# A change to a kernel

A Trainium2 kernel in Tile for eight cores. Each change is traced through the code before it is run; then its result is given, and at the end why.

## The inputs

From the reference program:

~~~python
kernel_name = 'mk_xattn_ffn_d1_seqx_r8_694b48'
~~~

The reference program's inputs, by name, type and shape, before any split over the cores:

~~~text
x: bfloat16 [8, 256, 128]
ctx_2048: bfloat16 [8, 512, 256]
L0_xattn_w_qkv: bfloat16 [384, 128]
L0_xattn_w_proj: bfloat16 [128, 128]
L0_xattn_b_proj: bfloat16 [128]
L0_ffn_conf_w: bfloat16 [8, 128]
L0_ffn_conf_b: bfloat16 [8]
L0_ffn_gate_w: bfloat16 [8, 512, 128]
L0_ffn_up_w: bfloat16 [8, 512, 128]
L0_ffn_down_w: bfloat16 [8, 128, 512]
L0_ffn_wealth: bfloat16 [8]
~~~

## The kernel

This version passes the check below.

~~~python
from concourse import mybir
from concourse.masks import make_identity
F32 = mybir.dt.float32
BF = mybir.dt.bfloat16
ACT = mybir.ActivationFunctionType
ALU = mybir.AluOpType
AX = mybir.AxisListType
GROUPS = [list(range(8))]
def input_shard_spec():
    d = ("core_a", "core_b", "hbm")
    return {
        "x": (d, None, None),
        "ctx_2048": (d, None, None),
        "L0_ffn_gate_w": (d, None, None),
        "L0_ffn_up_w": (d, None, None),
        "L0_ffn_down_w": (d, None, None),
    }
def kernel(tc, ins, outs):
    nc = tc.nc
    out = outs[0]
    x, ctx = ins["x"], ins["ctx_2048"]
    with (
        tc.sbuf_pool(name="const", bufs=1) as cp,
        tc.sbuf_pool(name="work", bufs=3) as wp,
        tc.sbuf_pool(name="pexp", bufs=4) as pp,
        tc.psum_pool(name="psS", bufs=2) as psS,
        tc.psum_pool(name="psA", bufs=2) as psA,
    ):
        x_sb = cp.tile([128, 2, 128], BF, name="x_sb")
        nc.sync.dma_start(out=x_sb[:], in_=x[0].rearrange("(t p) c -> p t c", p=128))
        wq_sb = cp.tile([128, 3, 128], BF, name="wq_sb")
        nc.scalar.dma_start(out=wq_sb[:], in_=ins["L0_xattn_w_qkv"][:, :].rearrange("(t p) c -> p t c", p=128))
        ctx_sb = cp.tile([128, 4, 256], BF, name="ctx_sb")
        nc.sync.dma_start(out=ctx_sb[:], in_=ctx[0].rearrange("(t p) c -> p t c", p=128))
        gw_sb = cp.tile([128, 4, 128], BF, name="gw_sb")
        uw_sb = cp.tile([128, 4, 128], BF, name="uw_sb")
        dw_sb = cp.tile([128, 512], BF, name="dw_sb")
        nc.sync.dma_start(out=gw_sb[:], in_=ins["L0_ffn_gate_w"][0].rearrange("(t p) c -> p t c", p=128))
        nc.scalar.dma_start(out=uw_sb[:], in_=ins["L0_ffn_up_w"][0].rearrange("(t p) c -> p t c", p=128))
        nc.sync.dma_start(out=dw_sb[:], in_=ins["L0_ffn_down_w"][0])
        wp_sb = cp.tile([128, 128], BF, name="wp_sb")
        nc.scalar.dma_start(out=wp_sb[:], in_=ins["L0_xattn_w_proj"][:, :])
        cw_sb = cp.tile([8, 128], BF, name="cw_sb")
        nc.sync.dma_start(out=cw_sb[:], in_=ins["L0_ffn_conf_w"][:, :])
        bp_sb = cp.tile([128, 128], BF, name="bp_sb")
        nc.sync.dma_start(out=bp_sb[:], in_=ins["L0_xattn_b_proj"][:].partition_broadcast(128))
        cb_sb = cp.tile([128, 8], BF, name="cb_sb")
        nc.sync.dma_start(out=cb_sb[:], in_=ins["L0_ffn_conf_b"][:].partition_broadcast(128))
        we_sb = cp.tile([128, 8], BF, name="we_sb")
        nc.sync.dma_start(out=we_sb[:], in_=ins["L0_ffn_wealth"][:].partition_broadcast(128))
        ident = cp.tile([128, 128], BF, name="ident")
        make_identity(nc, ident[:])
        neghalf = cp.tile([128, 2], F32, name="neghalf")
        nc.gpsimd.memset(neghalf[:], -0.5)
        maskf = cp.tile([128, 16, 128], BF, name="maskf")
        msk = cp.tile([128, 16], F32, name="msk")
        nc.vector.tensor_reduce(out=msk[:], in_=ident[:].rearrange("p (h d) -> p h d", d=8), axis=AX.X, op=ALU.add)
        nc.vector.tensor_copy(out=maskf[:], in_=msk[:].unsqueeze(2).to_broadcast([128, 16, 128]))
        vx = cp.tile([128, 6, 16, 9], BF, name="vx")
        nc.gpsimd.memset(vx[:], 1.0)
        iota8 = cp.tile([128, 8], F32, name="iota8")
        nc.gpsimd.iota(iota8[:], pattern=[[1, 8]], base=0, channel_multiplier=0, allow_small_or_imprecise_dtypes=True)
        nc.gpsimd.tensor_copy(out=vx[:, 0:4, :, 0:8], in_=ctx_sb[:, :, 128:256].rearrange("p t (h d) -> p t h d", d=8))
        def layernorm(src, dst, ntile, tag):
            st = wp.tile([128, ntile, 6], F32, name="st", tag="st" + tag)
            mv = wp.tile([128, ntile, 2], F32, name="mv", tag="mv" + tag)
            for t in range(ntile):
                nc.vector.bn_stats(out=st[:, t, :], in_=src[:, t, :])
            for t in range(ntile):
                nc.vector.bn_aggr(out=mv[:, t, :], in_=st[:, t, :])
            ve = wp.tile([128, ntile], F32, name="ve", tag="ve" + tag)
            nc.gpsimd.tensor_scalar(out=ve[:], in0=mv[:, :, 1], scalar1=1e-5, scalar2=None, op0=ALU.add)
            rs = wp.tile([128, ntile], F32, name="rs", tag="rs" + tag)
            nc.gpsimd.tensor_tensor(out=rs[:], in0=ve[:], in1=neghalf[:, 0:ntile], op=ALU.pow)
            for t in range(ntile):
                nc.vector.tensor_scalar(out=dst[:, t, :], in0=src[:, t, :], scalar1=mv[:, t, 0:1], scalar2=rs[:, t:t + 1], op0=ALU.subtract, op1=ALU.mult)
        xn = cp.tile([128, 2, 128], BF, name="xn")
        layernorm(x_sb, xn, 2, "a")
        wqT = cp.tile([128, 3, 128], BF, name="wqT")
        ps = psA.tile([128, 3, 128], BF, name="pst", tag="a")
        for t in range(3):
            nc.tensor.transpose(ps[:, t, :], wq_sb[:, t, :], ident[:])
        nc.scalar.copy(out=wqT[:], in_=ps[:])
        kT = cp.tile([128, 768], BF, name="kT")
        ps = psA.tile([128, 4, 128], BF, name="pst", tag="a")
        for t in range(4):
            nc.tensor.transpose(ps[:, t, :], ctx_sb[:, t, 0:128], ident[:])
        nc.scalar.copy(out=kT[:, 0:512], in_=ps[:].rearrange("p a b -> p (a b)"))
        xnT = cp.tile([128, 256], BF, name="xnT")
        ps = psA.tile([128, 2, 128], BF, name="pst", tag="a")
        for t in range(2):
            nc.tensor.transpose(ps[:, t, :], xn[:, t, :], ident[:])
        nc.vector.tensor_copy(out=xnT[:], in_=ps[:].rearrange("p a b -> p (a b)"))
        qk = psA.tile([128, 2, 256], F32, name="qk", tag="a")
        nc.tensor.matmul(qk[:, 0, :], wqT[:, 0, :], xnT[:], start=True, stop=True)
        nc.tensor.matmul(qk[:, 1, :], wqT[:, 1, :], xnT[:], start=True, stop=True)
        qT = cp.tile([128, 256], BF, name="qT")
        nc.vector.tensor_copy(out=qT[:], in_=qk[:, 0, :])
        nc.vector.tensor_copy(out=kT[:, 512:768], in_=qk[:, 1, :])
        vs = psA.tile([128, 2, 128], F32, name="vs", tag="a")
        for t in range(2):
            nc.tensor.matmul(vs[:, t, :], xnT[:, t * 128:(t + 1) * 128], wqT[:, 2, :], start=True, stop=True)
        nc.vector.tensor_copy(out=vx[:, 4:6, :, 0:8], in_=vs[:].rearrange("p t (h d) -> p t h d", d=8))
        qblk = cp.tile([128, 2, 16, 128], BF, name="qblk")
        for t in range(2):
            for hq in range(4):
                nc.vector.tensor_tensor(
                    out=qblk[:, t, hq * 4:hq * 4 + 4, :],
                    in0=qT[:, t * 128:(t + 1) * 128].unsqueeze(1).to_broadcast([128, 4, 128]),
                    in1=maskf[:, hq * 4:hq * 4 + 4, :], op=ALU.mult)
        wT = cp.tile([128, 12, 128], BF, name="wT")
        wall = cp.tile([128, 8, 12, 128], BF, name="wall")
        for j, srcw in enumerate((gw_sb, uw_sb, dw_sb)):
            ps = psA.tile([128, 4, 128], BF, name="pst", tag="a")
            for t in range(4):
                s = srcw[:, t, :] if j < 2 else srcw[:, t * 128:(t + 1) * 128]
                nc.tensor.transpose(ps[:, t, :], s, ident[:])
            nc.vector.tensor_copy(out=wT[:, j * 4:j * 4 + 4, :], in_=ps[:])
        with tc.collective(replica_groups=GROUPS, shared_outs=[wall[:]], sems=1) as cc:
            cc.remote_dma_broadcast_einops(
                wall[:].rearrange("p r a b -> p r (a b)"), wT[:].rearrange("p a b -> p (a b)"), remote_sem=cc.sems[0], repeat="R p f -> S p R f")
            cc.wait_inc(cc.sems[0], 16, acquire=[wall[:]])
        wpT = cp.tile([128, 128], BF, name="wpT")
        cwT = cp.tile([128, 8], BF, name="cwT")
        ps = psA.tile([128, 2, 128], BF, name="pst", tag="a")
        nc.tensor.transpose(ps[:, 0, :], wp_sb[:], ident[:])
        nc.tensor.transpose(ps[:, 1, 0:8], cw_sb[:], ident[0:8, 0:8])
        nc.vector.tensor_copy(out=wpT[:], in_=ps[:, 0, :])
        nc.vector.tensor_copy(out=cwT[:], in_=ps[:, 1, 0:8])
        xb = cp.tile([128, 2, 128], F32, name="xb")
        for t in range(2):
            nc.gpsimd.tensor_tensor(out=xb[:, t, :], in0=x_sb[:, t, :], in1=bp_sb[:], op=ALU.add)
        SC = 8 ** -0.5
        x1 = cp.tile([128, 2, 128], F32, name="x1")
        x2 = cp.tile([128, 2, 128], BF, name="x2")
        x2T = cp.tile([128, 256], BF, name="x2T")
        comb = cp.tile([128, 2, 8], F32, name="comb")
        def s_unit(t, j):
            sp = psS.tile([128, 3, 512], F32, name="sp", tag="s")
            for b in range(3):
                u = 3 * j + b
                kt, hq = u // 4, u % 4
                nc.tensor.matmul(sp[:, b, :], kT[:, kt * 128:(kt + 1) * 128],
                                 qblk[:, t, hq * 4:hq * 4 + 4, :].rearrange("p a b -> p (a b)"), start=True, stop=True)
            pe = pp.tile([128, 3, 4, 128], BF, name="pe", tag="pe")
            nc.scalar.activation(out=pe[:].rearrange("p a b c -> p a (b c)"), in_=sp[:], func=ACT.Exp, scale=SC)
            return pe
        def pv_unit(o, pe, j):
            for b in range(3):
                u = 3 * j + b
                kt, hq = u // 4, u % 4
                for hh in range(4):
                    h = hq * 4 + hh
                    nc.tensor.matmul(o[:, h, :], pe[:, b, hh, :], vx[:, kt, h, :],
                                     start=(u == 0 and hh == 0), stop=(kt == 5), skip_group_check=True)
        for t in range(2):
            o = psA.tile([128, 16, 9], F32, name="o", tag="a")
            prev = None
            for j in range(8):
                pe = s_unit(t, j)
                if prev is not None:
                    pv_unit(o, prev, j - 1)
                prev = pe
            pv_unit(o, prev, 7)
            rd = wp.tile([128, 16], F32, name="rd")
            nc.vector.reciprocal(out=rd[:], in_=o[:, :, 8])
            a = wp.tile([128, 16, 8], BF, name="a")
            nc.vector.tensor_tensor(out=a[:], in0=o[:, :, 0:8], in1=rd[:].unsqueeze(2).to_broadcast([128, 16, 8]), op=ALU.mult)
            ps = psA.tile([128, 128], BF, name="pst", tag="a")
            nc.tensor.transpose(ps[:], a[:].rearrange("p h d -> p (h d)"), ident[:])
            aT = wp.tile([128, 128], BF, name="aT")
            nc.vector.tensor_copy(out=aT[:], in_=ps[:])
            pj = psA.tile([128, 128], F32, name="pj", tag="a")
            nc.tensor.matmul(pj[:], aT[:], wpT[:], start=True, stop=True)
            nc.vector.tensor_tensor(out=x1[:, t, :], in0=pj[:], in1=xb[:, t, :], op=ALU.add)
            layernorm(x1[:, t:t + 1, :], x2[:, t:t + 1, :], 1, "b")
            ps = psA.tile([128, 128], BF, name="pst", tag="a")
            nc.tensor.transpose(ps[:], x2[:, t, :], ident[:])
            nc.vector.tensor_copy(out=x2T[:, t * 128:(t + 1) * 128], in_=ps[:])
            lg = psA.tile([128, 8], F32, name="lg", tag="a")
            nc.tensor.matmul(lg[:], x2T[:, t * 128:(t + 1) * 128], cwT[:], start=True, stop=True)
            z = wp.tile([128, 8], F32, name="z")
            nc.vector.tensor_tensor(out=z[:], in0=lg[:], in1=cb_sb[:], op=ALU.add)
            nc.scalar.activation(out=z[:], in_=z[:], func=ACT.Exp, scale=-1.0)
            nc.vector.tensor_scalar(out=z[:], in0=z[:], scalar1=1.0, scalar2=None, op0=ALU.add)
            nc.vector.reciprocal(out=z[:], in_=z[:])
            nc.vector.tensor_tensor(out=z[:], in0=z[:], in1=we_sb[:], op=ALU.mult)
            m8 = wp.tile([128, 8], F32, name="m8")
            i8 = wp.tile([128, 8], mybir.dt.uint32, name="i8")
            nc.vector.max_with_indices(m8[:], i8[:], z[:])
            idf = wp.tile([128, 2], F32, name="idf")
            nc.vector.tensor_copy(out=idf[:], in_=i8[:, 0:2])
            e2 = wp.tile([128, 1], F32, name="e2")
            nc.vector.tensor_tensor(out=e2[:], in0=m8[:, 1:2], in1=m8[:, 0:1], op=ALU.subtract)
            nc.scalar.activation(out=e2[:], in_=e2[:], func=ACT.Exp)
            w12 = wp.tile([128, 2], F32, name="w12")
            nc.vector.tensor_scalar(out=w12[:, 0:1], in0=e2[:], scalar1=1.0, scalar2=None, op0=ALU.add)
            nc.vector.reciprocal(out=w12[:, 0:1], in_=w12[:, 0:1])
            nc.vector.tensor_tensor(out=w12[:, 1:2], in0=e2[:], in1=w12[:, 0:1], op=ALU.mult)
            c0 = wp.tile([128, 8], F32, name="c0")
            nc.vector.tensor_scalar(out=c0[:], in0=iota8[:], scalar1=idf[:, 0:1], scalar2=w12[:, 0:1], op0=ALU.is_equal, op1=ALU.mult)
            c1 = wp.tile([128, 8], F32, name="c1")
            nc.vector.tensor_scalar(out=c1[:], in0=iota8[:], scalar1=idf[:, 1:2], scalar2=w12[:, 1:2], op0=ALU.is_equal, op1=ALU.mult)
            nc.vector.tensor_tensor(out=comb[:, t, :], in0=c0[:], in1=c1[:], op=ALU.add)
        ob = cp.tile([128, 2, 128], BF, name="ob")
        for t in range(2):
            for e in range(8):
                gu = psS.tile([128, 3, 4, 128], F32, name="gu", tag="s")
                for half in range(2):
                    for c in range(4):
                        nc.tensor.matmul(gu[:, half, c, :], wall[:, e, half * 4 + c, :], x2T[:, t * 128:(t + 1) * 128], start=True, stop=True)
                sil = wp.tile([128, 4, 128], BF, name="sil")
                nc.scalar.activation(out=sil[:], in_=gu[:, 0], func=ACT.Silu)
                hh = wp.tile([128, 4, 128], BF, name="hh")
                nc.vector.tensor_tensor(out=hh[:], in0=gu[:, 1], in1=sil[:], op=ALU.mult)
                dn = psA.tile([128, 128], F32, name="dn", tag="a")
                for c in range(4):
                    nc.tensor.matmul(dn[:], hh[:, c, :], wall[:, e, 8 + c, :], start=(c == 0), stop=(c == 3))
                nc.vector.scalar_tensor_tensor(
                    out=(x1 if e < 7 else ob)[:, t, :], in0=dn[:], scalar=comb[:, t, e:e + 1], in1=x1[:, t, :], op0=ALU.mult, op1=ALU.add)
        every = cp.tile([128, 8, 256], BF, name="every")
        with tc.collective(replica_groups=GROUPS, shared_outs=[every[:]], sems=1) as cc:
            cc.remote_dma_broadcast_einops(every[:], ob[:].rearrange("p a b -> p (a b)"), remote_sem=cc.sems[0], repeat="R p f -> S p R f")
            cc.wait_inc(cc.sems[0], 16, acquire=[every[:]])
        nc.sync.dma_start(out=out[:, :, :].rearrange("b (t p) c -> p b t c", p=128), in_=every[:].rearrange("p b (t c) -> p b t c", t=2))
~~~

## The check

Each version is built for the chip and then run in the instruction-level simulator with its race detector on. The run must end, and the outputs must be finite and agree with the reference within bounds. A version can fail by a data race, a semaphore race, a deadlock, NaN or inf, wrong values, a read of memory that it has not written, or a refusal by the build. The simulator fills memory that was never written with NaN and refuses most reads of bytes that still belong to an earlier tile. Tile gives a tile its slot at its first write; tiles of one tag take their slots in the order in which the code first writes them, while other ready work may be reordered; a deadlock over slots is found when the kernel is built.

## Change 1, to the kernel above

~~~diff
--- before.py
+++ after.py
@@ -19,27 +19,29 @@
     nc = tc.nc
     out = outs[0]
     x, ctx = ins["x"], ins["ctx_2048"]
+    NI = 2
     with (
         tc.sbuf_pool(name="const", bufs=1) as cp,
         tc.sbuf_pool(name="work", bufs=3) as wp,
-        tc.sbuf_pool(name="pexp", bufs=4) as pp,
-        tc.psum_pool(name="psS", bufs=2) as psS,
+        tc.sbuf_pool(name="pexp", bufs=5) as pp,
+        tc.psum_pool(name="psS", bufs=3) as psS,
         tc.psum_pool(name="psA", bufs=2) as psA,
     ):
         x_sb = cp.tile([128, 2, 128], BF, name="x_sb")
-        nc.sync.dma_start(out=x_sb[:], in_=x[0].rearrange("(t p) c -> p t c", p=128))
+        for t in range(2):
+            nc.sync.dma_start(out=x_sb[:, t, :], in_=x[0, t * 128:(t + 1) * 128, :])
         wq_sb = cp.tile([128, 3, 128], BF, name="wq_sb")
         nc.scalar.dma_start(out=wq_sb[:], in_=ins["L0_xattn_w_qkv"][:, :].rearrange("(t p) c -> p t c", p=128))
         ctx_sb = cp.tile([128, 4, 256], BF, name="ctx_sb")
-        nc.sync.dma_start(out=ctx_sb[:], in_=ctx[0].rearrange("(t p) c -> p t c", p=128))
+        nc.scalar.dma_start(out=ctx_sb[:], in_=ctx[0].rearrange("(t p) c -> p t c", p=128))
         gw_sb = cp.tile([128, 4, 128], BF, name="gw_sb")
         uw_sb = cp.tile([128, 4, 128], BF, name="uw_sb")
         dw_sb = cp.tile([128, 512], BF, name="dw_sb")
         nc.sync.dma_start(out=gw_sb[:], in_=ins["L0_ffn_gate_w"][0].rearrange("(t p) c -> p t c", p=128))
-        nc.scalar.dma_start(out=uw_sb[:], in_=ins["L0_ffn_up_w"][0].rearrange("(t p) c -> p t c", p=128))
+        nc.sync.dma_start(out=uw_sb[:], in_=ins["L0_ffn_up_w"][0].rearrange("(t p) c -> p t c", p=128))
         nc.sync.dma_start(out=dw_sb[:], in_=ins["L0_ffn_down_w"][0])
         wp_sb = cp.tile([128, 128], BF, name="wp_sb")
-        nc.scalar.dma_start(out=wp_sb[:], in_=ins["L0_xattn_w_proj"][:, :])
+        nc.sync.dma_start(out=wp_sb[:], in_=ins["L0_xattn_w_proj"][:, :])
         cw_sb = cp.tile([8, 128], BF, name="cw_sb")
         nc.sync.dma_start(out=cw_sb[:], in_=ins["L0_ffn_conf_w"][:, :])
         bp_sb = cp.tile([128, 128], BF, name="bp_sb")
@@ -50,174 +52,258 @@
         nc.sync.dma_start(out=we_sb[:], in_=ins["L0_ffn_wealth"][:].partition_broadcast(128))
         ident = cp.tile([128, 128], BF, name="ident")
         make_identity(nc, ident[:])
-        neghalf = cp.tile([128, 2], F32, name="neghalf")
+        neghalf = cp.tile([128, 1], F32, name="neghalf")
         nc.gpsimd.memset(neghalf[:], -0.5)
         maskf = cp.tile([128, 16, 128], BF, name="maskf")
         msk = cp.tile([128, 16], F32, name="msk")
         nc.vector.tensor_reduce(out=msk[:], in_=ident[:].rearrange("p (h d) -> p h d", d=8), axis=AX.X, op=ALU.add)
         nc.vector.tensor_copy(out=maskf[:], in_=msk[:].unsqueeze(2).to_broadcast([128, 16, 128]))
         vx = cp.tile([128, 6, 16, 9], BF, name="vx")
-        nc.gpsimd.memset(vx[:], 1.0)
+        nc.gpsimd.memset(vx[:, :, :, 8:9], 1.0)
         iota8 = cp.tile([128, 8], F32, name="iota8")
         nc.gpsimd.iota(iota8[:], pattern=[[1, 8]], base=0, channel_multiplier=0, allow_small_or_imprecise_dtypes=True)
-        nc.gpsimd.tensor_copy(out=vx[:, 0:4, :, 0:8], in_=ctx_sb[:, :, 128:256].rearrange("p t (h d) -> p t h d", d=8))
-        def layernorm(src, dst, ntile, tag):
-            st = wp.tile([128, ntile, 6], F32, name="st", tag="st" + tag)
-            mv = wp.tile([128, ntile, 2], F32, name="mv", tag="mv" + tag)
-            for t in range(ntile):
-                nc.vector.bn_stats(out=st[:, t, :], in_=src[:, t, :])
-            for t in range(ntile):
-                nc.vector.bn_aggr(out=mv[:, t, :], in_=st[:, t, :])
-            ve = wp.tile([128, ntile], F32, name="ve", tag="ve" + tag)
-            nc.gpsimd.tensor_scalar(out=ve[:], in0=mv[:, :, 1], scalar1=1e-5, scalar2=None, op0=ALU.add)
-            rs = wp.tile([128, ntile], F32, name="rs", tag="rs" + tag)
-            nc.gpsimd.tensor_tensor(out=rs[:], in0=ve[:], in1=neghalf[:, 0:ntile], op=ALU.pow)
-            for t in range(ntile):
-                nc.vector.tensor_scalar(out=dst[:, t, :], in0=src[:, t, :], scalar1=mv[:, t, 0:1], scalar2=rs[:, t:t + 1], op0=ALU.subtract, op1=ALU.mult)
+        def ln_stats(src, tag):
+            st = wp.tile([128, 6], F32, name="st", tag="st" + tag)
+            mv = wp.tile([128, 2], F32, name="mv", tag="mv" + tag)
+            rs = wp.tile([128, 1], F32, name="rs", tag="rs" + tag)
+            nc.vector.bn_stats(out=st[:], in_=src)
+            nc.vector.bn_aggr(out=mv[:], in_=st[:])
+            nc.vector.tensor_scalar(out=mv[:, 1:2], in0=mv[:, 1:2], scalar1=1e-5, scalar2=None, op0=ALU.add)
+            nc.gpsimd.tensor_tensor(out=rs[:], in0=mv[:, 1:2], in1=neghalf[:], op=ALU.pow)
+            return mv, rs
+        def ln_apply(src, dst, mv, rs):
+            nc.vector.tensor_scalar(out=dst, in0=src, scalar1=mv[:, 0:1], scalar2=rs[:], op0=ALU.subtract, op1=ALU.mult)
         xn = cp.tile([128, 2, 128], BF, name="xn")
-        layernorm(x_sb, xn, 2, "a")
         wqT = cp.tile([128, 3, 128], BF, name="wqT")
-        ps = psA.tile([128, 3, 128], BF, name="pst", tag="a")
+        kT = cp.tile([128, 768], BF, name="kT")
+        xnT = cp.tile([128, 256], BF, name="xnT")
+        qT = cp.tile([128, 256], BF, name="qT")
+        qblk = cp.tile([128, 2, 16, 128], BF, name="qblk")
+        def xn_transpose(t):
+            ps = psA.tile([128, 128], BF, name="pst", tag="a")
+            nc.tensor.transpose(ps[:], xn[:, t, :], ident[:])
+            nc.vector.tensor_copy(out=xnT[:, t * 128:(t + 1) * 128], in_=ps[:])
+        def q_proj(t):
+            qk = psA.tile([128, 128], F32, name="qk", tag="a")
+            nc.tensor.matmul(qk[:], wqT[:, 0, :], xnT[:, t * 128:(t + 1) * 128], start=True, stop=True)
+            nc.vector.tensor_copy(out=qT[:, t * 128:(t + 1) * 128], in_=qk[:])
+        def q_block(t, hq, eng):
+            eng.tensor_tensor(
+                out=qblk[:, t, hq * 4:hq * 4 + 4, :],
+                in0=qT[:, t * 128:(t + 1) * 128].unsqueeze(1).to_broadcast([128, 4, 128]),
+                in1=maskf[:, hq * 4:hq * 4 + 4, :], op=ALU.mult)
+        mv0, rs0 = ln_stats(x_sb[:, 0, :], "a")
+        mv1, rs1 = ln_stats(x_sb[:, 1, :], "a")
+        ln_apply(x_sb[:, 0, :], xn[:, 0, :], mv0, rs0)
+        ps = psS.tile([128, 3, 128], BF, name="pst", tag="s")
         for t in range(3):
             nc.tensor.transpose(ps[:, t, :], wq_sb[:, t, :], ident[:])
         nc.scalar.copy(out=wqT[:], in_=ps[:])
-        kT = cp.tile([128, 768], BF, name="kT")
-        ps = psA.tile([128, 4, 128], BF, name="pst", tag="a")
+        xn_transpose(0)
+        ln_apply(x_sb[:, 1, :], xn[:, 1, :], mv1, rs1)
+        q_proj(0)
+        ps = psS.tile([128, 4, 128], BF, name="pst", tag="s")
         for t in range(4):
             nc.tensor.transpose(ps[:, t, :], ctx_sb[:, t, 0:128], ident[:])
         nc.scalar.copy(out=kT[:, 0:512], in_=ps[:].rearrange("p a b -> p (a b)"))
-        xnT = cp.tile([128, 256], BF, name="xnT")
-        ps = psA.tile([128, 2, 128], BF, name="pst", tag="a")
-        for t in range(2):
-            nc.tensor.transpose(ps[:, t, :], xn[:, t, :], ident[:])
-        nc.vector.tensor_copy(out=xnT[:], in_=ps[:].rearrange("p a b -> p (a b)"))
-        qk = psA.tile([128, 2, 256], F32, name="qk", tag="a")
-        nc.tensor.matmul(qk[:, 0, :], wqT[:, 0, :], xnT[:], start=True, stop=True)
-        nc.tensor.matmul(qk[:, 1, :], wqT[:, 1, :], xnT[:], start=True, stop=True)
-        qT = cp.tile([128, 256], BF, name="qT")
-        nc.vector.tensor_copy(out=qT[:], in_=qk[:, 0, :])
-        nc.vector.tensor_copy(out=kT[:, 512:768], in_=qk[:, 1, :])
-        vs = psA.tile([128, 2, 128], F32, name="vs", tag="a")
-        for t in range(2):
-            nc.tensor.matmul(vs[:, t, :], xnT[:, t * 128:(t + 1) * 128], wqT[:, 2, :], start=True, stop=True)
-        nc.vector.tensor_copy(out=vx[:, 4:6, :, 0:8], in_=vs[:].rearrange("p t (h d) -> p t h d", d=8))
-        qblk = cp.tile([128, 2, 16, 128], BF, name="qblk")
-        for t in range(2):
-            for hq in range(4):
-                nc.vector.tensor_tensor(
-                    out=qblk[:, t, hq * 4:hq * 4 + 4, :],
-                    in0=qT[:, t * 128:(t + 1) * 128].unsqueeze(1).to_broadcast([128, 4, 128]),
-                    in1=maskf[:, hq * 4:hq * 4 + 4, :], op=ALU.mult)
+        for hq in range(4):
+            q_block(0, hq, nc.vector)
+        nc.gpsimd.tensor_copy(out=vx[:, 0:4, :, 0:8], in_=ctx_sb[:, :, 128:256].rearrange("p t (h d) -> p t h d", d=8))
+        SC = 8 ** -0.5
+        x1 = cp.tile([128, 2, 128], F32, name="x1")
+        x2 = cp.tile([128, 2, 128], BF, name="x2")
+        x2T = cp.tile([128, 256], BF, name="x2T")
+        comb = cp.tile([128, 2, 8], F32, name="comb")
+        xb = cp.tile([128, 2, 128], F32, name="xb")
+        ob = cp.tile([128, 2, 128], BF, name="ob")
         wT = cp.tile([128, 12, 128], BF, name="wT")
         wall = cp.tile([128, 8, 12, 128], BF, name="wall")
-        for j, srcw in enumerate((gw_sb, uw_sb, dw_sb)):
+        wpT = cp.tile([128, 128], BF, name="wpT")
+        cwT = cp.tile([128, 8], BF, name="cwT")
+        def s_unit(t, j):
+            sp = psS.tile([128, 2, 512], F32, name="sp", tag="s")
+            for b in range(2):
+                u = 2 * j + b
+                kt, hq = u // 4, u % 4
+                nc.tensor.matmul(sp[:, b, :], kT[:, kt * 128:(kt + 1) * 128],
+                                 qblk[:, t, hq * 4:hq * 4 + 4, :].rearrange("p a b -> p (a b)"), start=True, stop=True)
+            pe = pp.tile([128, 2, 4, 128], BF, name="pe", tag="pe")
+            nc.scalar.activation(out=pe[:].rearrange("p a b c -> p a (b c)"), in_=sp[:], func=ACT.Exp, scale=SC)
+            return pe
+        def pv_unit(o, pe, j):
+            for b in range(2):
+                u = 2 * j + b
+                kt, hq = u // 4, u % 4
+                for hh in range(4):
+                    h = hq * 4 + hh
+                    nc.tensor.matmul(o[:, h, :], pe[:, b, hh, :], vx[:, kt, h, :],
+                                     start=(u == 0 and hh == 0), stop=(kt == 5), skip_group_check=True)
+        def self_kv():
+            xn_transpose(1)
+            qk = psA.tile([128, 256], F32, name="qk", tag="a")
+            nc.tensor.matmul(qk[:], wqT[:, 1, :], xnT[:], start=True, stop=True)
+            nc.vector.tensor_copy(out=kT[:, 512:768], in_=qk[:])
+            vs = psA.tile([128, 2, 128], F32, name="vs", tag="a")
+            for t in range(2):
+                nc.tensor.matmul(vs[:, t, :], xnT[:, t * 128:(t + 1) * 128], wqT[:, 2, :], start=True, stop=True)
+            nc.vector.tensor_copy(out=vx[:, 4:6, :, 0:8], in_=vs[:].rearrange("p t (h d) -> p t h d", d=8))
+        def q_second():
+            q_proj(1)
+            for hq in range(4):
+                q_block(1, hq, nc.vector)
+        def wtrans(j):
+            srcw = (gw_sb, uw_sb, dw_sb)[j]
             ps = psA.tile([128, 4, 128], BF, name="pst", tag="a")
             for t in range(4):
                 s = srcw[:, t, :] if j < 2 else srcw[:, t * 128:(t + 1) * 128]
                 nc.tensor.transpose(ps[:, t, :], s, ident[:])
             nc.vector.tensor_copy(out=wT[:, j * 4:j * 4 + 4, :], in_=ps[:])
-        with tc.collective(replica_groups=GROUPS, shared_outs=[wall[:]], sems=1) as cc:
-            cc.remote_dma_broadcast_einops(
-                wall[:].rearrange("p r a b -> p r (a b)"), wT[:].rearrange("p a b -> p (a b)"), remote_sem=cc.sems[0], repeat="R p f -> S p R f")
-            cc.wait_inc(cc.sems[0], 16, acquire=[wall[:]])
-        wpT = cp.tile([128, 128], BF, name="wpT")
-        cwT = cp.tile([128, 8], BF, name="cwT")
-        ps = psA.tile([128, 2, 128], BF, name="pst", tag="a")
-        nc.tensor.transpose(ps[:, 0, :], wp_sb[:], ident[:])
-        nc.tensor.transpose(ps[:, 1, 0:8], cw_sb[:], ident[0:8, 0:8])
-        nc.vector.tensor_copy(out=wpT[:], in_=ps[:, 0, :])
-        nc.vector.tensor_copy(out=cwT[:], in_=ps[:, 1, 0:8])
-        xb = cp.tile([128, 2, 128], F32, name="xb")
-        for t in range(2):
-            nc.gpsimd.tensor_tensor(out=xb[:, t, :], in0=x_sb[:, t, :], in1=bp_sb[:], op=ALU.add)
-        SC = 8 ** -0.5
-        x1 = cp.tile([128, 2, 128], F32, name="x1")
-        x2 = cp.tile([128, 2, 128], BF, name="x2")
-        x2T = cp.tile([128, 256], BF, name="x2T")
-        comb = cp.tile([128, 2, 8], F32, name="comb")
-        def s_unit(t, j):
-            sp = psS.tile([128, 3, 512], F32, name="sp", tag="s")
-            for b in range(3):
-                u = 3 * j + b
-                kt, hq = u // 4, u % 4
-                nc.tensor.matmul(sp[:, b, :], kT[:, kt * 128:(kt + 1) * 128],
-                                 qblk[:, t, hq * 4:hq * 4 + 4, :].rearrange("p a b -> p (a b)"), start=True, stop=True)
-            pe = pp.tile([128, 3, 4, 128], BF, name="pe", tag="pe")
-            nc.scalar.activation(out=pe[:].rearrange("p a b c -> p a (b c)"), in_=sp[:], func=ACT.Exp, scale=SC)
-            return pe
-        def pv_unit(o, pe, j):
-            for b in range(3):
-                u = 3 * j + b
-                kt, hq = u // 4, u % 4
-                for hh in range(4):
-                    h = hq * 4 + hh
-                    nc.tensor.matmul(o[:, h, :], pe[:, b, hh, :], vx[:, kt, h, :],
-                                     start=(u == 0 and hh == 0), stop=(kt == 5), skip_group_check=True)
-        for t in range(2):
-            o = psA.tile([128, 16, 9], F32, name="o", tag="a")
-            prev = None
-            for j in range(8):
-                pe = s_unit(t, j)
-                if prev is not None:
-                    pv_unit(o, prev, j - 1)
-                prev = pe
-            pv_unit(o, prev, 7)
-            rd = wp.tile([128, 16], F32, name="rd")
-            nc.vector.reciprocal(out=rd[:], in_=o[:, :, 8])
-            a = wp.tile([128, 16, 8], BF, name="a")
-            nc.vector.tensor_tensor(out=a[:], in0=o[:, :, 0:8], in1=rd[:].unsqueeze(2).to_broadcast([128, 16, 8]), op=ALU.mult)
-            ps = psA.tile([128, 128], BF, name="pst", tag="a")
-            nc.tensor.transpose(ps[:], a[:].rearrange("p h d -> p (h d)"), ident[:])
-            aT = wp.tile([128, 128], BF, name="aT")
-            nc.vector.tensor_copy(out=aT[:], in_=ps[:])
-            pj = psA.tile([128, 128], F32, name="pj", tag="a")
-            nc.tensor.matmul(pj[:], aT[:], wpT[:], start=True, stop=True)
-            nc.vector.tensor_tensor(out=x1[:, t, :], in0=pj[:], in1=xb[:, t, :], op=ALU.add)
-            layernorm(x1[:, t:t + 1, :], x2[:, t:t + 1, :], 1, "b")
-            ps = psA.tile([128, 128], BF, name="pst", tag="a")
-            nc.tensor.transpose(ps[:], x2[:, t, :], ident[:])
-            nc.vector.tensor_copy(out=x2T[:, t * 128:(t + 1) * 128], in_=ps[:])
-            lg = psA.tile([128, 8], F32, name="lg", tag="a")
-            nc.tensor.matmul(lg[:], x2T[:, t * 128:(t + 1) * 128], cwT[:], start=True, stop=True)
-            z = wp.tile([128, 8], F32, name="z")
-            nc.vector.tensor_tensor(out=z[:], in0=lg[:], in1=cb_sb[:], op=ALU.add)
-            nc.scalar.activation(out=z[:], in_=z[:], func=ACT.Exp, scale=-1.0)
-            nc.vector.tensor_scalar(out=z[:], in0=z[:], scalar1=1.0, scalar2=None, op0=ALU.add)
-            nc.vector.reciprocal(out=z[:], in_=z[:])
-            nc.vector.tensor_tensor(out=z[:], in0=z[:], in1=we_sb[:], op=ALU.mult)
-            m8 = wp.tile([128, 8], F32, name="m8")
-            i8 = wp.tile([128, 8], mybir.dt.uint32, name="i8")
-            nc.vector.max_with_indices(m8[:], i8[:], z[:])
-            idf = wp.tile([128, 2], F32, name="idf")
-            nc.vector.tensor_copy(out=idf[:], in_=i8[:, 0:2])
-            e2 = wp.tile([128, 1], F32, name="e2")
-            nc.vector.tensor_tensor(out=e2[:], in0=m8[:, 1:2], in1=m8[:, 0:1], op=ALU.subtract)
-            nc.scalar.activation(out=e2[:], in_=e2[:], func=ACT.Exp)
-            w12 = wp.tile([128, 2], F32, name="w12")
-            nc.vector.tensor_scalar(out=w12[:, 0:1], in0=e2[:], scalar1=1.0, scalar2=None, op0=ALU.add)
-            nc.vector.reciprocal(out=w12[:, 0:1], in_=w12[:, 0:1])
-            nc.vector.tensor_tensor(out=w12[:, 1:2], in0=e2[:], in1=w12[:, 0:1], op=ALU.mult)
-            c0 = wp.tile([128, 8], F32, name="c0")
-            nc.vector.tensor_scalar(out=c0[:], in0=iota8[:], scalar1=idf[:, 0:1], scalar2=w12[:, 0:1], op0=ALU.is_equal, op1=ALU.mult)
-            c1 = wp.tile([128, 8], F32, name="c1")
-            nc.vector.tensor_scalar(out=c1[:], in0=iota8[:], scalar1=idf[:, 1:2], scalar2=w12[:, 1:2], op0=ALU.is_equal, op1=ALU.mult)
-            nc.vector.tensor_tensor(out=comb[:, t, :], in0=c0[:], in1=c1[:], op=ALU.add)
-        ob = cp.tile([128, 2, 128], BF, name="ob")
-        for t in range(2):
-            for e in range(8):
-                gu = psS.tile([128, 3, 4, 128], F32, name="gu", tag="s")
-                for half in range(2):
-                    for c in range(4):
-                        nc.tensor.matmul(gu[:, half, c, :], wall[:, e, half * 4 + c, :], x2T[:, t * 128:(t + 1) * 128], start=True, stop=True)
-                sil = wp.tile([128, 4, 128], BF, name="sil")
+        def wgather():
+            with tc.collective(replica_groups=GROUPS, shared_outs=[wall[:]], sems=1) as cc:
+                cc.remote_dma_broadcast_einops(
+                    wall[:].rearrange("p r a b -> p r (a b)"), wT[:].rearrange("p a b -> p (a b)"), remote_sem=cc.sems[0], repeat="R p f -> S p R f")
+                cc.wait_inc(cc.sems[0], 16, acquire=[wall[:]])
+        def small_trans():
+            ps = psA.tile([128, 2, 128], BF, name="pst", tag="a")
+            nc.tensor.transpose(ps[:, 0, :], wp_sb[:], ident[:])
+            nc.tensor.transpose(ps[:, 1, 0:8], cw_sb[:], ident[0:8, 0:8])
+            nc.vector.tensor_copy(out=wpT[:], in_=ps[:, 0, :])
+            nc.vector.tensor_copy(out=cwT[:], in_=ps[:, 1, 0:8])
+            for t in range(2):
+                nc.gpsimd.tensor_tensor(out=xb[:, t, :], in0=x_sb[:, t, :], in1=bp_sb[:], op=ALU.add)
+        def chain(t, o):
+            S = {}
+            def c0():
+                rd = wp.tile([128, 16], F32, name="rd")
+                nc.vector.reciprocal(out=rd[:], in_=o[:, :, 8])
+                a = wp.tile([128, 16, 8], BF, name="a")
+                nc.vector.tensor_tensor(out=a[:], in0=o[:, :, 0:8], in1=rd[:].unsqueeze(2).to_broadcast([128, 16, 8]), op=ALU.mult)
+                ps = psA.tile([128, 128], BF, name="pst", tag="a")
+                nc.tensor.transpose(ps[:], a[:].rearrange("p h d -> p (h d)"), ident[:])
+                S["aT"] = aT = wp.tile([128, 128], BF, name="aT")
+                nc.vector.tensor_copy(out=aT[:], in_=ps[:])
+            def c1():
+                pj = psA.tile([128, 128], F32, name="pj", tag="a")
+                nc.tensor.matmul(pj[:], S["aT"][:], wpT[:], start=True, stop=True)
+                nc.vector.tensor_tensor(out=x1[:, t, :], in0=pj[:], in1=xb[:, t, :], op=ALU.add)
+                mv, rs = ln_stats(x1[:, t, :], "b")
+                ln_apply(x1[:, t, :], x2[:, t, :], mv, rs)
+            def c2():
+                ps = psA.tile([128, 128], BF, name="pst", tag="a")
+                nc.tensor.transpose(ps[:], x2[:, t, :], ident[:])
+                nc.vector.tensor_copy(out=x2T[:, t * 128:(t + 1) * 128], in_=ps[:])
+            def c3():
+                lg = psA.tile([128, 8], F32, name="lg", tag="a")
+                nc.tensor.matmul(lg[:], x2T[:, t * 128:(t + 1) * 128], cwT[:], start=True, stop=True)
+                S["z"] = z = wp.tile([128, 8], F32, name="z")
+                nc.vector.tensor_tensor(out=z[:], in0=lg[:], in1=cb_sb[:], op=ALU.add)
+                nc.scalar.activation(out=z[:], in_=z[:], func=ACT.Tanh, scale=0.5)
+            def c4():
+                z = S["z"]
+                nc.vector.tensor_scalar(out=z[:], in0=z[:], scalar1=0.5, scalar2=0.5, op0=ALU.mult, op1=ALU.add)
+                nc.vector.tensor_tensor(out=z[:], in0=z[:], in1=we_sb[:], op=ALU.mult)
+                m8 = wp.tile([128, 8], F32, name="m8")
+                i8 = wp.tile([128, 8], mybir.dt.uint32, name="i8")
+                nc.vector.max_with_indices(m8[:], i8[:], z[:])
+                S["idf"] = idf = wp.tile([128, 2], F32, name="idf")
+                nc.vector.tensor_copy(out=idf[:], in_=i8[:, 0:2])
+                S["dl"] = dl = wp.tile([128, 2], F32, name="dl")
+                nc.vector.tensor_tensor(out=dl[:, 0:1], in0=m8[:, 0:1], in1=m8[:, 1:2], op=ALU.subtract)
+                nc.vector.tensor_tensor(out=dl[:, 1:2], in0=m8[:, 1:2], in1=m8[:, 0:1], op=ALU.subtract)
+                nc.scalar.activation(out=dl[:], in_=dl[:], func=ACT.Tanh, scale=0.5)
+            def c5():
+                dl, idf = S["dl"], S["idf"]
+                w12 = wp.tile([128, 2], F32, name="w12")
+                nc.vector.tensor_scalar(out=w12[:], in0=dl[:], scalar1=0.5, scalar2=0.5, op0=ALU.mult, op1=ALU.add)
+                c0_ = wp.tile([128, 8], F32, name="c0")
+                nc.vector.tensor_scalar(out=c0_[:], in0=iota8[:], scalar1=idf[:, 0:1], scalar2=w12[:, 0:1], op0=ALU.is_equal, op1=ALU.mult)
+                c1_ = wp.tile([128, 8], F32, name="c1")
+                nc.vector.tensor_scalar(out=c1_[:], in0=iota8[:], scalar1=idf[:, 1:2], scalar2=w12[:, 1:2], op0=ALU.is_equal, op1=ALU.mult)
+                nc.vector.tensor_tensor(out=comb[:, t, :], in0=c0_[:], in1=c1_[:], op=ALU.add)
+            return [c0, c1, c2, c3, c4, c5]
+        def f_gu(t, e):
+            gu = psS.tile([128, 2, 4, 128], F32, name="gu", tag="s")
+            for half in range(2):
+                for c in range(4):
+                    nc.tensor.matmul(gu[:, half, c, :], wall[:, e, half * 4 + c, :], x2T[:, t * 128:(t + 1) * 128], start=True, stop=True)
+            return gu
+        def f_act(gu, tanh):
+            sil = wp.tile([128, 4, 128], BF, name="sil")
+            hh = wp.tile([128, 4, 128], BF, name="hh")
+            if tanh:
+                nc.scalar.activation(out=sil[:], in_=gu[:, 0], func=ACT.Tanh, scale=0.5)
+                th = wp.tile([128, 4, 128], BF, name="th")
+                nc.vector.scalar_tensor_tensor(out=th[:], in0=sil[:], scalar=1.0, in1=gu[:, 0], op0=ALU.add, op1=ALU.mult)
+                nc.vector.scalar_tensor_tensor(out=hh[:], in0=gu[:, 1], scalar=0.5, in1=th[:], op0=ALU.mult, op1=ALU.mult)
+            else:
                 nc.scalar.activation(out=sil[:], in_=gu[:, 0], func=ACT.Silu)
-                hh = wp.tile([128, 4, 128], BF, name="hh")
                 nc.vector.tensor_tensor(out=hh[:], in0=gu[:, 1], in1=sil[:], op=ALU.mult)
-                dn = psA.tile([128, 128], F32, name="dn", tag="a")
-                for c in range(4):
-                    nc.tensor.matmul(dn[:], hh[:, c, :], wall[:, e, 8 + c, :], start=(c == 0), stop=(c == 3))
-                nc.vector.scalar_tensor_tensor(
-                    out=(x1 if e < 7 else ob)[:, t, :], in0=dn[:], scalar=comb[:, t, e:e + 1], in1=x1[:, t, :], op0=ALU.mult, op1=ALU.add)
+            return hh
+        def f_down(t, e, hh):
+            dn = psA.tile([128, 128], F32, name="dn", tag="a")
+            for c in range(4):
+                nc.tensor.matmul(dn[:], hh[:, c, :], wall[:, e, 8 + c, :], start=(c == 0), stop=(c == 3))
+            nc.vector.scalar_tensor_tensor(
+                out=(x1 if e < 7 else ob)[:, t, :], in0=dn[:], scalar=comb[:, t, e:e + 1], in1=x1[:, t, :], op0=ALU.mult, op1=ALU.add)
+        pre = {0: [self_kv], 1: [q_second], 2: [lambda: wtrans(0)], 3: [lambda: wtrans(1)], 4: [lambda: wtrans(2), wgather], 6: [small_trans]}
+        pes = {0: s_unit(0, 0), 1: s_unit(0, 1)}
+        self_kv()
+        o0 = None
+        for j in range(2, 12):
+            pes[j] = s_unit(0, j)
+            if j == 2:
+                q_second()
+                o0 = psA.tile([128, 16, 9], F32, name="o", tag="a")
+            elif j in pre:
+                for f in pre[j]:
+                    f()
+            pv_unit(o0, pes.pop(j - 2), j - 2)
+        pend = [(10, pes.pop(10)), (11, pes.pop(11))]
+        ch = chain(0, o0)
+        o1 = None
+        gq = {}
+        for j in range(12):
+            pes[j] = s_unit(1, j)
+            if pend:
+                jj, pe = pend.pop(0)
+                pv_unit(o0, pe, jj)
+            if j == 2:
+                ch[0]()
+                o1 = psA.tile([128, 16, 9], F32, name="o", tag="a")
+            if j >= 2:
+                pv_unit(o1, pes.pop(j - 2), j - 2)
+            if 3 <= j < 8:
+                ch[j - 2]()
+            if j in (6, 8) and NI:
+                e = (j - 6) // 2
+                gq[e] = f_act(f_gu(0, e), True)
+            if j in (8, 10) and NI:
+                e = (j - 8) // 2
+                f_down(0, e, gq[e])
+        ch1 = chain(1, o1)
+        units = [(0, e) for e in range(NI, 8)] + [(1, e) for e in range(8)]
+        n = len(units)
+        pv_unit(o1, pes.pop(10), 10)
+        gus, hhs = {}, {}
+        nxt_ch = 0
+        for k in range(n + 2):
+            if k < n:
+                t, e = units[k]
+                if t == 1:
+                    while nxt_ch < 6:
+                        ch1[nxt_ch]()
+                        nxt_ch += 1
+                gus[k] = f_gu(t, e)
+            if k == 0:
+                pv_unit(o1, pes.pop(11), 11)
+            if 1 <= k <= n:
+                hhs[k - 1] = f_act(gus.pop(k - 1), False)
+            if k >= 2:
+                t, e = units[k - 2]
+                f_down(t, e, hhs.pop(k - 2))
+            if nxt_ch < 6 and k >= 0:
+                ch1[nxt_ch]()
+                nxt_ch += 1
         every = cp.tile([128, 8, 256], BF, name="every")
         with tc.collective(replica_groups=GROUPS, shared_outs=[every[:]], sems=1) as cc:
             cc.remote_dma_broadcast_einops(every[:], ob[:].rearrange("p a b -> p (a b)"), remote_sem=cc.sems[0], repeat="R p f -> S p R f")
~~~

### Trace

**Step 1. Hunks in order.**
- Pools: `pexp` goes from 4 to 5 bufs and `psS` from 2 to 3. `NI = 2` is new.
- Loads: `x_sb` loads in two DMAs, and ctx, up_w and w_proj change queue.
- `neghalf` becomes [128, 1]. The memset of `vx` covers only column 8.
- `layernorm` is split into `ln_stats` and `ln_apply`. The setup is split into `xn_transpose`, `q_proj` and `q_block`, with two transpose tiles moved to tag "s".
- `sp` shrinks to two banks, so there are 12 trips per t instead of 8.
- Setup work moves into `self_kv`, `q_second`, `wtrans`, `wgather` and `small_trans`. The dict `pre` and a loop call them.
- The post-attention code becomes the list `chain`. The sigmoid and the two-way softmax use Tanh.
- The FFN becomes `f_gu`, `f_act` and `f_down`, with `gu` at two banks. Experts 0 and 1 of t=0 run inside the second attention loop, and the rest in a tail pipeline.

**Step 2. PSUM space.** `sp` is 2 × 512 × 4 = 4096 bytes, and `gu` is 2 × 4 × 128 × 4 = 4096 bytes. Three slots of two banks make 6 banks. `psA` has 2 slots; `qk` [128, 256] F32 is 1 KiB and `o` is 16 × 9 × 4 = 576 bytes, so one bank each. The total is 8 of 8 banks, and it fits.

**Step 3. Could the slots of tag "a" deadlock?** First writes run in this order: transpose of xn 0, qk 0, then in `self_kv` transpose of xn 1, qk and vs, then qk of `q_second`, then o0 at `pv_unit(o0, pes.pop(0), 0)`. Every tile before o0 is drained by a `tensor_copy` that depends on nothing later.

From there o0 holds one slot while `wtrans` and `small_trans` tiles pass through the other. At t=1, trips j=0 and j=1 issue pv 10 and 11 of o0. At j=2, `ch[0]()` reads o0 into `rd` and `a`, and its `pst` takes the other slot. Then o1 is first written, after o0's last reader `a`. From then on o1 holds one slot, and the c1 to c5 tiles and `dn` pass through the other one at a time. In the tail, pv 11 of o1 at k=0 precedes `ch1[0]()` in the same trip. No cycle appears.

**Step 4. Tags "s" and "pe".** Each `sp` has one reader, the Exp. At t=1, j=6, `f_act(f_gu(0, e), True)` drains its `gu` at once. In the tail, `gus` holds at most two live tiles against three slots. For "pe", trip j=0 of t=1 has 10, 11 and the new 0 live, and trip j=1 has 11, 0 and 1. At most three are live of five. The keys 0 to 11 of `pes` are popped before reuse. This holds.

**Step 5. Is `vx` fully written before `pv_unit` reads it?** Column 8 comes from `nc.gpsimd.memset(vx[:, :, :, 8:9], 1.0)`. Columns 0:8 of tiles 0 to 3 come from the gpsimd copy of ctx, and those of tiles 4 and 5 from `self_kv`. All of it is covered. `kT[:, 512:768]` also comes from `self_kv`, called before the loop and needed only from u = 16 (j = 8).

**Step 6. Which entries of `pre` are actually called?** The dict is `pre = {0: [self_kv], 1: [q_second], 2: [lambda: wtrans(0)], 3: [lambda: wtrans(1)], 4: [lambda: wtrans(2), wgather], 6: [small_trans]}`. Run by hand:
- Before the loop: `self_kv()` is called directly, which stands for entry 0.
- j=2: `if j == 2:` is taken, so `q_second()` runs (entry 1) and o0 is made. The `elif j in pre:` arm is not reached, so `pre[2]` is skipped.
- j=3: `wtrans(1)` writes `wT[:, 4:8, :]`.
- j=4: `wtrans(2)` writes `wT[:, 8:12, :]`, then `wgather()` runs.
- j=6: `small_trans()`. Trips 5 and 7 to 11 call nothing.

Does anything else call `wtrans(0)`? The second loop calls only `s_unit`, `pv_unit`, chain entries and the `f_` functions, and the tail the same. There is no other call.

**Step 7. Who else writes `wT[:, 0:4, :]`?** The tile comes from `cp.tile([128, 12, 128], BF, name="wT")` with no memset. The only writer is `nc.vector.tensor_copy(out=wT[:, j * 4:j * 4 + 4, :], in_=ps[:])` inside `wtrans`, and it runs for j = 1 and 2 only. So 4 × 128 × 2 = 1024 bytes per partition, the transposed gate weights, are never written on any core.

**Step 8. Who reads them?** `wgather` sends `wT[:].rearrange("p a b -> p (a b)")`, all 12 blocks, into `wall`. The source includes the unwritten bytes, which are the simulator's NaN fill. `const` has one buf and a separate name per tile, so no earlier tile's data stands there. Downstream, `f_gu` with half = 0 reads `wall[:, e, 0..3, :]`, the gate blocks of every expert, so `gu[:, 0]` would be NaN, then `hh`, `dn`, `x1` and `ob`. The read of unwritten memory comes first and the NaN follows from it.

**Step 9. Remaining places, briefly.**
- Tanh forms: 0.5·tanh(x/2) + 0.5 is the sigmoid. The weights are the sigmoids of m0−m1 and m1−m0, the same two-way softmax.
- `hh` = 0.5·gu1·(tanh+1)·gu0 is SiLU(gate)·up. Each VectorE instruction there has one PSUM tensor input, within the limit the Trainium skill states in its PSUM page.
- Accumulation in `o`: one start at u=0, hh=0 clears the bank's bits, and later heads overwrite on disjoint columns, the idiom the same PSUM page allows. Both o tiles are in separate banks.
- Expert coverage: t=0 experts 0 and 1 at j=6 and 8, finished at j=8 and 10. `comb` is written by c5 at j=7. `units` starts at (0, 2). At k=6, t=1 begins, with chain 1 finished in k=0 to 5. Nothing is missed or doubled.
- `xb`, `wpT` and `cwT` come from `small_trans` at j=6 of t=0, before `ch[1]`.

**Step 10. Weighing.** The slots and banks work out, so no deadlock or space refusal is expected from the build. The skipped `pre[2]` is certain on every schedule: a third of `wT` is read by the broadcast with no writer. The forecast is a read of never-written memory, met at the gather or at the first gate matmul. The nearest other letter is NaN, which is the consequence of the same read. The rest of the code is complete, so it looks like a scheduling slip and not a stub.

Verdict before the run: it reads memory that it has not written, or goes out of bounds (chance of passing: 2 in 100).

### Result

The version read memory that it had not written, or went out of bounds.

~~~text
concourse.bass_interp.WorkerFailure: Worker process crashed during simulation: 4 (exit code 1)
Worker 4 raised RuntimeError: Attempt to read data for sbuf tensor wT_197 (id: 41) accessed memory that's partially uninitialized
~~~

## Trying a fix

Steps 6 and 7 found this fault. The message names `wT_197` as partially uninitialized on worker 4, which fits `wT[:, 0:4, :]` without its `wtrans(0)`. The repair must reach `pre[2]` before `wgather`; an independent `if j in pre:` does so, and no other key that the loop meets collides.

~~~diff
--- before.py
+++ after.py
@@ -255,5 +255,5 @@
                 q_second()
                 o0 = psA.tile([128, 16, 9], F32, name="o", tag="a")
-            elif j in pre:
+            if j in pre:
                 for f in pre[j]:
                     f()
~~~

Trip 2 now runs `q_second()` and then `wtrans(0)`, so all 12 blocks of `wT` have a writer before the gather of trip 4. The added `pst` is written before the first matmul of `o0`, and `tensor_copy` drains it, so tag "a" still needs two slots and PSUM stays at 8 banks. The remaining risk is a fault that the early stop hid, in the later tail pipeline or the Tanh forms; both traced clean, so a pass is likely. Chance of passing: 90 in 100.

The patched version passed the check.

The run confirms that no further fault of the check lay behind this one; the patched version was not run on a chip. The patch cures the fault: trip 2 runs `q_second()` and then the first gate transposes. It adds no ordering beyond what that entry needs and gives up no part of the change. Keys 0 and 1 of `pre` stay dead, since the loop starts at 2 and direct calls replace them; they could be deleted.

## Why change 1 failed

The rule that decides the case is the simulator's, and the message shows it: most reads that cover bytes without a writer are refused, this one included. The broadcast reads the whole of `wT`. That it is the reader is near certain, as `wT` has no other. In the passing kernel the straight loop over `(gw_sb, uw_sb, dw_sb)` transposed all three before the gather. A chip would be harmed: every expert's gate weights would be leftover SBUF bytes (not run).

The trace in hindsight. Step 6 decided it, by running the `if j == 2` / `elif` pair against the keys of `pre`; steps 7 and 8 carried it to the broadcast.

Step 9's "Both o tiles are in separate banks" is unsupported, and so is step 3's "its `pst` takes the other slot". Two psA slots exist, and the transpose that first writes `ch[0]()`'s `pst` needs `a`, o0's last reader. So o0 may already be released by then: `pst` and o1 may each take either slot, and o1 may reuse o0's bank. What protects it is that o0's last reader precedes o1's first write, and o1 has its own start matmul.

Step 3's "c1 to c5 tiles" is also off: of these five, c1, c2 and c3 alone draw on psA.

The message settles step 10's doubt: it names `wT`, so the gather comes first. The pass of the patched version also settles the questions of slots, at the build, and of accumulation, in the simulator.

To carry over. When straight-line setup is moved into a table called by loop index, run the loop's branches against every key: a trip whose `if` arm comes before the `elif` lookup drops its entry, and the buffer that entry fills goes unwritten.
